# A change to a kernel

A Trainium2 kernel in raw Bass. Each change is traced through the code before it is run; then its result is given, and at the end why.

## The inputs

From the reference program:

~~~python
kernel_name = 'mk_decoder_postln_d1_seqx_r4_be1f2b'
~~~

The reference program's inputs, by name, type and shape:

~~~text
x: float32 [16, 128, 256]
ctx_1024: float32 [16, 128, 256]
L0_attn_Wq: float32 [256, 256]
L0_attn_bq: float32 [256]
L0_attn_Wk: float32 [256, 256]
L0_attn_bk: float32 [256]
L0_attn_Wv: float32 [256, 256]
L0_attn_bv: float32 [256]
L0_attn_Wo: float32 [256, 256]
L0_attn_bo: float32 [256]
L0_attn_ln_g: float32 [256]
L0_attn_ln_b: float32 [256]
L0_xattn_Wq: float32 [256, 256]
L0_xattn_bq: float32 [256]
L0_xattn_Wk: float32 [256, 256]
L0_xattn_bk: float32 [256]
L0_xattn_Wv: float32 [256, 256]
L0_xattn_bv: float32 [256]
L0_xattn_Wo: float32 [256, 256]
L0_xattn_bo: float32 [256]
L0_ffn_wg1: float32 [256, 64]
L0_ffn_bg1: float32 [64]
L0_ffn_wg2: float32 [64, 8]
L0_ffn_w_in: float32 [8, 256, 512]
L0_ffn_w_out: float32 [8, 512, 256]
~~~

## The kernel

This version passes the check below. Parts that the changes do not touch are left out, as marked.

~~~python
from contextlib import ExitStack
import numpy as np
import concourse.bass as bass
from concourse import mybir
f32 = mybir.dt.float32
f16 = mybir.dt.float16
bf16 = mybir.dt.bfloat16
ACT = mybir.ActivationFunctionType
ALU = mybir.AluOpType
AX = mybir.AxisListType
NB, S, D = 16, 128, 256
NH, DH = 16, 16
NE, HID, G = 8, 512, 64
P = 128
# ... lines 15 to 20 left out
EARLY = 10
HALVES = 2
TW = HALVES * P
MAXT = (2 * NB * S + NE * (TW - 1)) // TW
FULL = -(-(2 * S * EARLY - NE * (TW - 1)) // TW)
NX = 7
CAP = NB * S + TW
RW = D + 6
RB, RG, RI = D, D + 2, D + 4
# ... lines 30 to 35 left out
def decoder_layer(nc, x, ctx, wpack, rows, vecs, wg1, bg1, wg2, w_in, w_out, out):
    bkt = nc.dram_tensor("bkt", (NE * CAP + TW, RW), f32).ap()
    parts = nc.dram_tensor("parts", (SPARE + 2 * NB * S, D), f32).ap()
    es = ExitStack()
    with es:
        def sb(name, shape, dt=f32):
            return es.enter_context(nc.sbuf_tensor(name, shape, dt))
        def pair(name, shape, dt=f32):
            return [sb(f"{name}{i}", shape, dt) for i in range(2)]
        def sem(name):
            return es.enter_context(nc.semaphore(name))
# ... lines 47 to 58 left out
        weights = sb("weights", [P, 4096])
        wh = weights[:, 0:KC * NHL // 2].bitcast(f16).rearrange("p (k n) -> p k n", k=KC)
        wl = weights[:, KC * NHL // 2:KC * NHL].bitcast(f16).rearrange("p (k n) -> p k n", k=KC)
        wf = weights[:, KC * NHL:KC * (NHL + NFL)].rearrange("p (k n) -> p k n", k=KC)
        scratch = sb("scratch", [P, 4096])
        stage = scratch[:, 0:KC * NHL].rearrange("p (k n) -> p k n", k=KC)
        XC = pair("XC", [P, 2 * KC, P])
        XCTh = pair("XCTh", [P, 2 * KC, P], f16)
        XCTl = pair("XCTl", [P, 2 * KC, P], f16)
        XB = pair("XB", [P, D])
        QV = pair("QV", [P, 2 * D])
        qmax = pair("qmax", [P, NH])
        QS = pair("QS", [P, D])
        QE = pair("QE", [P, D])
        qsum = pair("qsum", [P, NH])
        qrec = pair("qrec", [P, NH])
        kmax = pair("kmax", [P, KC])
# ... lines 76 to 78 left out
        krec = pair("krec", [P, KC])
        QKT = pair("QKT", [P, 2 * KC, P])
        ST = pair("ST", [P, KC, P])
        OT = pair("OT", [P, KC, P])
# ... lines 83 to 86 left out
        R = pair("R", [P, 2, D])
        R1, R2 = ([r[:, k, :] for r in R] for k in range(2))
        X1 = pair("X1", [P, D])
        X1T = pair("X1T", [P, KC, P])
        K2 = pair("K2", [P, KC, P])
        V2 = pair("V2", [P, NH, 32])
# ... lines 93 to 100 left out
        NT = pair("NT", [P, 2, KC, P])
        O2T = [t[:, 0, :, :] for t in NT]
        REC = sb("REC", [P, NB, RW])
        X2T = pair("X2T", [P, KC, P])
        rows_all = sb("rows_all", [P, NB, D])
        EX = [rows_all[:, 8 * p:8 * p + 8, :].rearrange("q b d -> q (b d)")
              .rearrange("q (u j t) -> q u j t", u=4, j=4) for p in range(2)]
        TX = [rows_all[:].rearrange("p b d -> p (b d)")[:, HALVES * RW * k:HALVES * RW * (k + 1)]
              .rearrange("p (f w) -> p f w", f=HALVES) for k in range(NX)]
        XR = [scratch[:, EARLY * P + D * k:EARLY * P + D * (k + 1)] for k in range(3)] + [sb("XR3", [P, D])[:]]
# ... lines 111 to 115 left out
        GG = scratch[0:G, 0:EARLY * P].rearrange("g (b t) -> g b t", t=P)
# ... lines 117 to 122 left out
        second = sb("second", [P, NB])
        LG = sb("LG", [P, EARLY, NE])
        PLC = sb("PLC", [P, EARLY + 1, NE])
        lower = sb("lower", [P, NE, NE])
        along_i = sb("along_i", [P, 32], mybir.dt.int32)
        along = sb("along", [P, 32])
# ... lines 129 to 131 left out
        spare_i = sb("spare_i", [P, MAXT, HALVES], mybir.dt.int32)
        spare_f = sb("spare_f", [P, MAXT, HALVES])
        down8 = sb("down8", [P, NE])
# ... lines 135 to 140 stand in the diff
        selh = sb("selh", [P, NB + 1, NE], f16)
        over = sb("over", [P, NE, NE])
# ... lines 143 to 148 left out
        end = sb("end", [P, NE])
# ... lines 150 to 153 left out
        dest = sb("dest", [P, 2, NB], mybir.dt.int32)
        pad = sb("pad", [P, NE], mybir.dt.int32)
        spot = HALVES * RW * NX
        free = rows_all[:].rearrange("p b d -> p (b d)")[:, spot:]
        passed = free[:, 0:MAXT * (NE + 1)].rearrange("p (t e) -> p t e", e=NE + 1)
        gate = free[:, 208:208 + 4 * MAXT].rearrange("p (t v f) -> p t v f", v=2, f=HALVES)
        home = free[:, 304:304 + 2 * MAXT].bitcast(mybir.dt.int32).rearrange("p (t f) -> p t f", f=HALVES)
        texp_f = sb("texp_f", [P, MAXT])
        down_f = sb("down_f", [P, MAXT])
        base_f = sb("base_f", [P, MAXT])
        texp = sb("texp", [P, MAXT], mybir.dt.int32)
        base = sb("base", [P, MAXT], mybir.dt.int32)
        mine = sb("mine", [P, HALVES, 2])
        picked = sb("picked", [P, 2, HALVES, 2])
# ... lines 168 to 170 left out
        EWF = [scratch[:, 2048 + 1024 * p:3072 + 1024 * p] for p in range(2)]
        TXh = [t[:].bitcast(f16).rearrange("p (c t) -> p c t", c=KC) for t in (QS[0], QS[1])]
        TXl = [t[:].bitcast(f16).rearrange("p (c t) -> p c t", c=KC) for t in (XB[0], XB[1])]
        HF = [scratch[:, 1024 * k:1024 * k + 1024].rearrange("p (h t) -> p h t", h=HC) for k in range(2)]
        HH = [t[:].bitcast(f16).rearrange("p (h t) -> p h t", h=HC) for t in QV]
        HL = [t[:].rearrange("p k d -> p (k d)").bitcast(f16).rearrange("p (h t) -> p h t", h=HC) for t in R]
        Y = [t[:].rearrange("p c t -> p (c t)").rearrange("p (f d) -> p f d", f=HALVES) for t in QKT]
# ... lines 178 to 182 left out
        bank = [es.enter_context(nc.psum_tensor(f"bank{i}", [P, 512], f32)) for i in range(8)]
# ... lines 184 to 190 left out
        s_prep = sem("s_prep")
# ... lines 192 to 209 left out
        s_nat, s_mx, s_mT_ps, s_mT = sem("s_nat"), sem("s_mx"), sem("s_mT_ps"), sem("s_mT")
        s_sc, s_ex, s_pv = sem("s_sc"), sem("s_ex"), sem("s_pv")
        s_ln, s_rec, s_nt, s_two, s_o2T = sem("s_ln"), sem("s_rec"), sem("s_nt"), sem("s_two"), sem("s_o2T")
        s_ao2, s_r2, s_x2, s_x2T, s_x2sb = sem("s_ao2"), sem("s_r2"), sem("s_x2"), sem("s_x2T"), sem("s_x2sb")
        s_gg, s_l_ps = sem("s_gg"), sem("s_l_ps")
        s_gh, s_gcp = sem("s_gh"), sem("s_gcp")
        s_ewld = [sem(f"s_ewld{q}") for q in range(2)]
        s_sel, s_cnt_ps, s_spare = sem("s_sel"), sem("s_cnt_ps"), sem("s_spare")
        s_lcp, s_pcp = sem("s_lcp"), sem("s_pcp")
# ... lines 219 to 225 stand in the diff
        s_yld = [sem(f"s_yld{g}") for g in range(NB // GT)]
        s_blank = sem("s_blank")
        s_ewh, s_ewl, s_up, s_hf = sem("s_ewh"), sem("s_ewl"), sem("s_up"), sem("s_hf")
        s_hh, s_hl, s_dn = sem("s_hh"), sem("s_hl"), sem("s_dn")
        s_put = [[sem(f"s_put{k}{f}") for f in range(HALVES)] for k in range(2)]
        s_fst, s_fve, s_frs = sem("s_fst"), sem("s_fve"), sem("s_frs")
        s_fy, s_outs = sem("s_fy"), sem("s_outs")
        s_fadd, s_fnm = sem("s_fadd"), sem("s_fnm")
# ... lines 234 to 240 stand in the diff
        def split3(pe, dst, a_h, a_l, b_h, b_l, n=KC):
            for c in range(n):
# ... lines 243 to 245 left out
        def one(word, emit):
            step, b = word.split(":")
            emit(step, int(b), int(b) % 2, int(b) // 2)
        def pipeline(head, order, emit, tail):
# ... lines 250 to 256 stand in the diff
            for word in tail.split():
                one(word, emit)
        block = es.enter_context(nc.Block())
        @block.sync
        def _(sp):
            sp.dma_start(vec[:], vecs).then_inc(s_vec_ld, 16)
            sp.dma_start(stage[:, :, 0:512], wpack[:, :, 0:512]).then_inc(s_w_ld[0], 16)
            def load(half, p):
                sp.dma_start(XC[p][:, 0:KC, :].rearrange("p k d -> p (k d)"), x_v[half, p]).then_inc(s_xld[p], 16)
                sp.dma_start(XC[p][:, KC:2 * KC, :].rearrange("p k d -> p (k d)"), ctx_v[half, p]).then_inc(s_cld[p], 16)
            load(0, 0)
            sp.dma_start(stage[:, :, CK:CK + D], wpack[:, :, CK:CK + D]).then_inc(s_w_ld[1], 16)
            sp.dma_start(rowb[:, RQV:RQV + 2 * D], rows[RQV:RQV + 2 * D].partition_broadcast(P)).then_inc(s_rows_ld, 16)
            load(0, 1)
# ... lines 271 to 279 left out
            def rows_of(first):
                return bkt[first, :].rearrange("(p f) w -> p f w", f=HALVES)
            blanks = blank[:].unsqueeze(1).to_broadcast([P, HALVES, RW])
            sp.wait_ge(s_blank, 4)
            sp.dma_start(rows_of(slice(NE * CAP, NE * CAP + TW)), blanks).then_inc(s_spare, 16)
            def emit(step, b, p, half):
                if step == "load" and past(b, 2):
                    sp.wait_ge(s_xcT, b - 1)
                    sp.wait_ge(s_xb, b - 1)
                    load(half, p)
                if step == "weights" and b >= 2:
                    if b >= 4:
                        sp.wait_ge(s_ewl, b - 3)
                    else:
                        sp.wait_ge(s_wsp_l, KC * 3)
# ... lines 295 to 301 stand in the diff
                first = sp.value_load(base[0:1, t:t + 1], min_val=0, max_val=NE * CAP)
                sp.dma_start(TX[t % NX], rows_of(bass.ds(first, TW))).then_inc(s_tld[t % NX], 16)
            sp.wait_ge(s_spare, 16)
            sp.wait_ge(s_pv, 4 * NB)
            sp.wait_ge(s_tables, 1)
            sp.wait_ge(s_scat[0], 16 * 2 * EARLY)
# ... lines 308 to 316 stand in the diff
            for t in range(FULL, MAXT):
                tile_load(t)
            for f in range(HALVES):
# ... lines 320 to 331 left out
        def _(pool):
# ... lines 333 to 339 left out
            for p in range(2):
                pool.memset(NM[p][:], 0.0).then_inc(s_cst, 1)
                pool.memset(V2[p][:], 0.0).then_inc(s_cst, 1)
# ... lines 343 to 363 left out
            pool.memset(blank[:, 0:RB], 0.0).then_inc(s_blank, 1)
            pool.memset(blank[:, RG:RW], 0.0).then_inc(s_blank, 1)
            pool.memset(blank[:, RB:RG], -1.0).then_inc(s_blank, 1)
            pool.iota(along_i[:], [[1, 32]], base=0, channel_multiplier=0).then_inc(s_cst, 1)
            pool.iota(ids_i[:], [[P, NB], [NB * S, 2]], base=SPARE, channel_multiplier=1).then_inc(s_cst, 1)
            pool.iota(spare_i[:], [[TW, MAXT], [P, HALVES]], base=0, channel_multiplier=1).then_inc(s_cst, 1)
# ... lines 370 to 377 left out
            def norm(n, p, b, src, dst, signal):
                power(n, p, b)
                pool.wait_ge(s_cstb, 6)
# ... lines 381 to 393 stand in the diff
                    if past(b, 2):
                        pool.wait_ge(s_qe, b - 1)
                    pool.tensor_tensor(QS[p][:].rearrange("p (h d) -> p h d", h=NH),
                                       QV[p][:, 0:D].rearrange("p (h d) -> p h d", h=NH),
                                       qmax[p][:].unsqueeze(2).to_broadcast([P, NH, DH]),
                                       ALU.subtract).then_inc(s_qs, 1)
                if step == "qn":
                    pool.wait_ge(s_qrec, b + 1)
                    pool.tensor_tensor(QE[p][:].rearrange("p (h d) -> p h d", h=NH),
                                       QE[p][:].rearrange("p (h d) -> p h d", h=NH),
                                       qrec[p][:].unsqueeze(2).to_broadcast([P, NH, DH]),
                                       ALU.mult).then_inc(s_qn, 1)
                if step == "xb":
# ... lines 407 to 410 left out
                    pool.tensor_tensor(XB[p][:], XC[p][:, 0:KC, :].rearrange("p k d -> p (k d)"), rowb[:, RO:RO + D], ALU.add)\
                        .then_inc(s_xb, 1)
                if step == "pw0":
# ... lines 414 to 416 left out
                if step == "n1":
# ... lines 418 to 420 left out
                    norm(1, p, b, R1[p], X1[p][:], s_x1)
                if step == "x1b":
# ... lines 423 to 428 left out
                    pool.tensor_tensor(XR[b % 4], X1[p][:], rowb[:, RO2:RO2 + D], ALU.add)\
                        .then_inc(s_x1b, 1)
                if step == "nr":
                    pool.wait_ge(s_cstb, 6)
                    pool.wait_ge(s_nt, b + 1)
                    pool.tensor_scalar(NT[p][:, 1, :, :], NT[p][:, 1, :, :], -1.0, 2.0, ALU.mult, ALU.add).then_inc(s_two, 1)
                    pool.wait_ge(s_two, b + 1)
                    pool.tensor_tensor(O2T[p], O2T[p], NT[p][:, 1, :, :], ALU.mult).then_inc(s_o2T, 1)
                if step == "pw2":
# ... lines 438 to 451 stand in the diff
                    pool.wait_ge(s_y, 2 * t + f + 1)
                    pool.nop(nofuse=True)
                    pool.indirect_dma_start(parts, bass.IndirectOffsetOnAxis(ap=home[:, t, f:f + 1], axis=0),
# ... lines 455 to 457 left out
            def sum_of_choices(g):
                rows = slice(GT * g, GT * g + GT)
                pool.wait_ge(s_yld[g], 32)
                pool.tensor_tensor(rows_all[:, rows, :], PT[0][:, rows, :], PT[1][:, rows, :], ALU.add).then_inc(s_fadd, 1)
# ... lines 462 to 468 left out
        def _(act):
            act.preload_act_table_set("natural_log_exp_and_others")
            def weights_high(q):
                cols = (slice(0, 512), slice(512, 768), slice(768, 1280))[q]
                act.wait_ge(s_w_ld[q], 16)
                act.activation(wh[:, :, cols], stage[:, :, cols], ACT.Copy, scale=PSCALE).then_inc(s_wsp_h, 1)
            weights_high(0)
            def gate_hidden(lo, hi):
                at = lo % EARLY
                act.wait_ge(s_gcp, hi)
                act.wait_ge(s_g_ld, 48)
                act.activation(GG[:, at:at + hi - lo, :], GG[:, at:at + hi - lo, :], ACT.Gelu,
                               bias=bg1_c[:], scale=2.0).then_inc(s_gg, 1)
            def copy(dst, src, signal, scale=1.0):
                act.activation(dst, src, ACT.Copy, scale=scale).then_inc(signal, 1)
            def emit(step, b, p, half):
# ... lines 485 to 518 left out
                if step == "OT":
# ... lines 520 to 522 left out
                    copy(OT[p][:], chunks(bank[B_O], KC), s_oT)
                if step == "X1T":
# ... lines 525 to 527 left out
                    copy(X1T[p][:], chunks(bank[B_X1], KC), s_x1sb)
                if step == "K2":
# ... lines 530 to 532 left out
                    for c in range(KC):
                        act.activation(K2[p][:, c, :], bank[B_KV][:, c * P:(c + 1) * P], ACT.Identity,
                                       bias=vec[:, VK2 + c:VK2 + c + 1], scale=1.0 / PSCALE).then_inc(s_k2, 1)
                if step == "V2":
# ... lines 537 to 539 left out
                    copy(V2[p][:].rearrange("p (i q) w -> p i (q w)", q=2).rearrange("p i (x d) -> p i x d", d=DH)[:, :, 0:4:3, :],
                         bank[B_KV][:, D:2 * D].rearrange("p (i q d) -> p i q d", q=2, d=DH), s_v2, 1.0 / PSCALE)
                if step == "QM0":
                    act.wait_ge(s_q2_ps, b + 1)
                    if past(b, 2):
                        act.wait_ge(s_sc, 4 * b - 4)
# ... lines 546 to 555 stand in the diff
                        act.wait_ge(s_sc, 4 * b - 4)
                    copy(MT[p][:], bank[B_MT][:, 0:P // 2].bitcast(bf16), s_mT)
# ... lines 558 to 564 left out
                if step == "lns":
                    act.wait_ge(s_pv, 4 * b + 4)
                    act.activation(LS[p][:], bank[B_PV][:, D:2 * D].rearrange("p (c t) -> p c t", c=KC), ACT.Ln).then_inc(s_ln, 1)
                if step == "rec":
                    act.wait_ge(s_ln, b + 1)
                    if past(b, 2):
                        act.wait_ge(s_nt, b - 1)
# ... lines 572 to 577 stand in the diff
                    act.activation(LE[:, rows, :], L[:, rows, :], ACT.Exp).then_inc(s_le, 1)
                if step == "second":
                    act.wait_ge(s_gap, b + 1)
                    rows = (slice(0, EARLY), slice(EARLY, NB))[b]
                    act.activation(second[:, rows], gap[:, rows], ACT.Exp).then_inc(s_second, 1)
                if step == "lcp":
                    act.wait_ge(s_l_ps, 1)
                    copy(LG[:].rearrange("p b e -> p (b e)"), LGP[0], s_lcp)
                if step == "pcp":
                    act.wait_ge(s_cnt_ps, 1)
                    copy(PLC[:].rearrange("p b e -> p (b e)"), PLP[0], s_pcp)
                if step == "X2T":
# ... lines 590 to 592 left out
                    copy(X2T[p][:], chunks(bank[B_X2], KC), s_x2sb)
                if step == "gcp":
                    act.wait_ge(s_gh, b + 1)
# ... lines 596 to 611 stand in the diff
                act.wait_ge(s_tT, t + 1)
                if t >= 2:
                    act.wait_ge(s_up, t - 1)
                copy(TXh[t % 2], chunks(bank[6 + t % 2], KC, TW), s_tTh)
            def hidden(t):
# ... lines 617 to 620 left out
                for g in range(2):
                    for dst, signal in ((HF, s_hf), (HH, s_hh)):
                        act.activation(dst[t % 2][:, 2 * g:2 * g + 2, :], chunks(bank[2 * (t % 2) + g], 2, TW),
# ... lines 624 to 632 left out
            for f in range(HALVES):
# ... lines 634 to 645 left out
        def _(dve):
            chain = [0]
            def small(op):
                chain[0] += 1
                op.then_inc(s_prep, 1)
                dve.wait_ge(s_prep, chain[0])
# ... lines 652 to 681 left out
            def stats(n, p, b, src):
# ... lines 683 to 690 left out
                dve.tensor_scalar(veps[n][p][:], mv[n][p][:, 1:2], grow, grow * EPS, ALU.mult, ALU.add).then_inc(s_ve[n], 1)
# ... lines 692 to 694 left out
            def choice(g, k):
                rows = groups[g]
                n = rows.stop - rows.start
                if g == 0:
                    dve.wait_ge(s_lcp, 1)
# ... lines 700 to 714 left out
                else:
                    dve.tensor_tensor(selh[:, rows, :], sel[:, 0, rows, :], sel[:, 1, rows, :], ALU.add).then_inc(s_sel, 1)
# ... lines 717 to 723 left out
            def second_gate(g):
                rows = groups[g]
                dve.wait_ge(s_second, g + 1)
                dve.tensor_tensor(REC[:, rows, RG + 1], second[:, rows], REC[:, rows, RG], ALU.mult).then_inc(s_rec_ok, 1)
            def destinations(g):
                rows = groups[g]
                n = rows.stop - rows.start
                if g == 0:
                    dve.wait_ge(s_pcp, 1)
# ... lines 733 to 736 left out
                small(dve.tensor_tensor(at_row[:, rows, :], place[:, 0:n, :], ecap[:].unsqueeze(1).to_broadcast([P, n, NE]), ALU.add))
                small(dve.tensor_tensor(spick[:, :, rows, :], sel[:, :, rows, :],
                                        at_row[:, rows, :].unsqueeze(1).to_broadcast([P, 2, n, NE]), ALU.mult))
                small(dve.tensor_reduce(dest_f[:, :, rows], spick[:, :, rows, :], AX.X, ALU.add))
                dve.tensor_copy(dest[:, :, rows], dest_f[:, :, rows]).then_inc(s_dest, 1)
                if g == 1:
                    small(dve.tensor_copy(total[:], place[:, n, :]))
                    dve.tensor_tensor(pad[:], total[:], ecap[:], ALU.add).then_inc(s_pad, 1)
            def over_steps(sizes, first, op):
                small(dve.tensor_tensor(over[:], sizes.unsqueeze(2).to_broadcast([P, NE, NE]),
                                        steps[:, first:first + NE].unsqueeze(1).to_broadcast([P, NE, NE]), op))
                small(dve.tensor_reduce(ntile[:], over[:], AX.X, ALU.add))
            def starts(first):
                small(dve.tensor_tensor(ahead[:], lower[:], ntile[:].unsqueeze(1).to_broadcast([P, NE, NE]), ALU.mult))
                small(dve.tensor_reduce(start[:], ahead[:], AX.X, ALU.add))
                if first:
                    small(dve.tensor_scalar(start[:], start[:], float(first), None, ALU.add))
            def tables(lo, hi):
                n = hi - lo
                small(dve.tensor_tensor(end[:], start[:], ntile[:], ALU.add))
                small(dve.tensor_tensor(passed[:, lo:hi, 0:NE], end[:].unsqueeze(1).to_broadcast([P, n, NE]),
                                        along[:, lo:hi].unsqueeze(2).to_broadcast([P, n, NE]), ALU.is_le))
                small(dve.tensor_reduce(texp_f[:, lo:hi], passed[:, lo:hi, 0:NE], AX.X, ALU.add))
                small(dve.tensor_scalar(down_f[:, lo:hi], texp_f[:, lo:hi], -1.0, float(NE), ALU.mult, ALU.add))
                small(dve.tensor_scalar(texp[:, lo:hi], texp_f[:, lo:hi], float(NE - 1), None, ALU.min))
                small(dve.scalar_tensor_tensor(origin[:, 0:NE], start[:], -float(TW), ecap[:], ALU.mult, ALU.add))
                if lo:
                    small(dve.scalar_tensor_tensor(origin[:, 0:NE], used[:], float(TW), origin[:, 0:NE], ALU.mult, ALU.add))
                small(dve.tensor_tensor(passed[:, lo:hi, :], along[:, 0:NE + 1].unsqueeze(1).to_broadcast([P, n, NE + 1]),
                                        texp_f[:, lo:hi].unsqueeze(2).to_broadcast([P, n, NE + 1]), ALU.is_equal))
                small(dve.tensor_tensor(passed[:, lo:hi, :], passed[:, lo:hi, :],
                                        origin[:].unsqueeze(1).to_broadcast([P, n, NE + 1]), ALU.mult))
                small(dve.tensor_reduce(base_f[:, lo:hi], passed[:, lo:hi, :], AX.X, ALU.add))
                small(dve.tensor_tensor(base_f[:, lo:hi], base_f[:, lo:hi], steps[:, lo:hi], ALU.add))
                dve.tensor_scalar(base[:, lo:hi], base_f[:, lo:hi], float(NE * CAP), None, ALU.min).then_inc(s_tables, 1)
            def full_tiles():
                over_steps(PLC[:, EARLY, :], 1, ALU.is_ge)
                starts(0)
                tables(0, FULL)
                small(dve.tensor_scalar(room[:], start[:], -1.0, float(FULL), ALU.mult, ALU.add))
                small(dve.tensor_scalar(room[:], room[:], 0.0, None, ALU.max))
                small(dve.tensor_tensor(used[:], room[:], ntile[:], ALU.min))
            def other_tiles():
                over_steps(total[:], 0, ALU.is_gt)
                small(dve.tensor_tensor(ntile[:], ntile[:], used[:], ALU.subtract))
                starts(FULL)
                tables(FULL, MAXT)
            def emit(step, b, p, half):
                first = isinstance(b, int) and b == 0
                if step == "XCTl":
                    dve.wait_ge(s_xcTh, b + 1)
                    dve.tensor_tensor(XCTl[p][:], chunks(bank[B_XC], 2 * KC), XCTh[p][:], ALU.subtract).then_inc(s_xcTl, 1)
# ... lines 789 to 796 left out
                if step == "qvsb":
# ... lines 798 to 803 left out
                    dve.scalar_tensor_tensor(QV[p][:], bank[B_QV][:, :], 1.0 / PSCALE, rowb[:, RQV:RQV + 2 * D],
                                             ALU.mult, ALU.add).then_inc(s_qv_sb, 1)
                if step == "kmax":
# ... lines 807 to 809 left out
                    dve.tensor_reduce(kmax[p][:], chunks(bank[B_KK], KC), AX.X, ALU.max).then_inc(s_km, 1)
                    dve.wait_ge(s_km, 2 * b + 1)
                    dve.scalar_tensor_tensor(kmax[p][:], kmax[p][:], 1.0 / PSCALE, vec[:, VK:VK + KC],
                                             ALU.mult, ALU.add).then_inc(s_km, 1)
# ... lines 814 to 816 left out
                    dve.tensor_tensor(knb[p][:], vec[:, VK:VK + KC], kmax[p][:], ALU.subtract).then_inc(s_knb, 1)
# ... lines 818 to 821 left out
                if step == "qsum":
                    dve.wait_ge(s_qe, b + 1)
                    dve.tensor_reduce(qsum[p][:], QE[p][:].rearrange("p (h d) -> p h d", h=NH), AX.X,
                                      ALU.add).then_inc(s_qsum, 1)
# ... lines 826 to 828 left out
                    dve.reciprocal(qrec[p][:], qsum[p][:]).then_inc(s_qrec, 1)
                if step == "krec":
                    dve.wait_ge(s_ke, 2 * b + 2)
                    dve.reciprocal(krec[p][:], ksum[p][:]).then_inc(s_krec, 1)
# ... lines 833 to 860 left out
                if step == "QM1":
# ... lines 862 to 864 left out
                    for q in range(2):
                        dve.tensor_scalar(QM[p][:, 1, q, :], bank[B_Q2B][:, 0:P], mask2[:, q:q + 1],
                                          bq2m[:, q, 1:2], ALU.mult, ALU.add).then_inc(s_qm1, 1)
                    if first:
                        constants()
                if step[:-1] == "mx":
# ... lines 871 to 874 left out
                    dve.tensor_reduce(NM[p][:, u, 0:4], chunks(bank[NAT_BANK[u]], 4), AX.X, ALU.max,
                                      negate=True).then_inc(s_mx, 1)
# ... lines 877 to 884 left out
                if step == "R2":
# ... lines 886 to 889 left out
                    dve.tensor_tensor(R2[p], bank[B_AO2][:, 0:D], XR[b % 4], ALU.add).then_inc(s_r2, 1)
                if step == "ewl" and b >= 2:
# ... lines 892 to 894 left out
                if step == "s2":
                    dve.wait_ge(s_r2, b + 1)
                    stats(2, p, b, R2[p])
                if step == "nr":
                    dve.wait_ge(s_nt, b + 1)
                    dve.tensor_scalar(NT[p][:, 1, :, :], NT[p][:, 1, :, :], -1.0, 2.0, ALU.mult, ALU.add).then_inc(s_two, 1)
                    dve.wait_ge(s_two, b + 1)
                    dve.tensor_tensor(O2T[p], O2T[p], NT[p][:, 1, :, :], ALU.mult).then_inc(s_o2T, 1)
                if step == "n2":
                    dve.wait_ge(s_rs[2], b + 1)
                    dve.wait_ge(s_x2, b)
                    dve.tensor_scalar(REC[:, b, 0:D], R2[p], mv[2][p][:, 0:1], rstd[2][p][:], ALU.subtract, ALU.mult).then_inc(s_x2, 1)
                if step in ("choice1", "choice2"):
                    choice(b, int(step[-1]) - 1)
                if step == "gate1":
                    first_gate(b)
                if step == "gate2":
                    second_gate(b)
                if step == "dest":
# ... lines 914 to 926 stand in the diff
                if t >= 2:
                    dve.wait_ge(s_up, t - 1)
                dve.tensor_tensor(TXl[t % 2], chunks(bank[6 + t % 2], KC, TW), TXh[t % 2], ALU.subtract).then_inc(s_tTl, 1)
# ... lines 930 to 938 left out
            def whose(t):
                rows = TX[t % NX]
                small(dve.tensor_scalar(mine[:], rows[:, :, RB:RB + 2], down_f[:, t:t + 1], None, ALU.is_equal))
                small(dve.tensor_tensor(picked[:], rows[:, :, RG:RG + 4].rearrange("p f (v k) -> p v f k", v=2),
                                        mine[:].unsqueeze(1).to_broadcast([P, 2, HALVES, 2]), ALU.mult))
                small(dve.tensor_reduce(gate[:, t, :, :], picked[:], AX.X, ALU.add))
                dve.tensor_tensor(home[:, t, :], gate[:, t, 1, :], spare_f[:, t, :], ALU.max).then_inc(s_home, 1)
            def gated(t):
                dve.wait_ge(s_dn, t + 1)
                for f in range(HALVES):
                    if t >= 2:
                        dve.wait_ge(s_put[t % 2][f], 16 * (t // 2))
                    dve.scalar_tensor_tensor(Y[t % 2][:, f, :], bank[4 + t % 2][:, f * D:(f + 1) * D],
                                             gate[:, t, 0, f:f + 1], TX[t % NX][:, f, 0:D],
                                             ALU.mult, ALU.add).then_inc(s_y, 1)
# ... lines 954 to 971 left out
            for g in range(NB // GT):
# ... lines 973 to 984 left out
                dve.tensor_scalar(fve[:, rows], fmv[:, rows, 1], EPS, None, ALU.add).then_inc(s_fve, 1)
# ... lines 986 to 989 left out
        def _(pe):
# ... lines 991 to 1001 left out
            def full(dst, a, b):
# ... lines 1003 to 1015 left out
            def gate_logits(lo, hi, signal):
                g = lo >= EARLY
                at = EARLY * g
                ps = LGP[g]
                for b in range(lo, hi):
                    last = pe.matmul(ps[:, (b - at) * NE:(b - at + 1) * NE], GG[:, b % EARLY, :], wg2_f[:],
                                     start=True, stop=True)
                if signal:
                    last.then_inc(s_l_ps, 1)
# ... lines 1025 to 1027 left out
            def counts(g):
                lo, hi = (0, EARLY, NB)[g], (0, EARLY, NB)[g + 1]
# ... lines 1030 to 1040 left out
            def emit(step, b, p, half):
# ... lines 1042 to 1053 left out
                if step == "qv":
# ... lines 1055 to 1064 left out
                    token_major(bank[B_QV][:, :], CQV, 2 * D, XCTh[p], XCTl[p]).then_inc(s_qv_ps, 1)
                if step == "kk":
# ... lines 1067 to 1073 left out
                    feature_major(bank[B_KK], CK, XCTh[p], XCTl[p]).then_inc(s_k_ps, 1)
# ... lines 1075 to 1085 left out
                if step == "mean":
                    pe.wait_ge(s_wo_fold, KC)
                    pe.wait_ge(s_bo_fold, 1)
                    full(bank[B_AO][:, D:2 * D], lambda c: mean[:], lambda c: wf[:, c, FO:FO + D]).then_inc(s_mean_ps, 1)
# ... lines 1090 to 1110 left out
                if step == "st":
# ... lines 1112 to 1120 left out
                if step == "oT":
# ... lines 1122 to 1134 left out
                if step == "ao":
                    if first:
                        pe.wait_ge(s_wo_mid, KC)
# ... lines 1138 to 1144 stand in the diff
                    full(bank[B_AO][:, 0:D], lambda c: OT[p][:, c, :], lambda c: wf[:, c, FO:FO + D]).then_inc(s_ao_ps, 1)
                if step == "x1T":
# ... lines 1147 to 1152 left out
                if step == "q2":
# ... lines 1154 to 1156 left out
                    if counted:
                        through(s_mx, 4, 4, b - 1)
# ... lines 1159 to 1162 left out
                    for f in range(KC):
                        last = full(bank[(B_Q2, B_Q2B)[f]][:, 0:P], lambda c: wf[:, c, FQ2 + f * P:FQ2 + (f + 1) * P],
                                    lambda c: X1T[p][:, c, :])
                    last.then_inc(s_q2_ps, 1)
                if step == "nat":
                    pe.wait_ge(s_k2, 2 * b + 2)
                    pe.wait_ge(s_qm0, 2 * b + 2)
                    pe.wait_ge(s_qm1, 2 * b + 2)
                    through(s_ke, 2, 2, b + 2)
# ... lines 1172 to 1179 stand in the diff
                        through(s_qkT, 1, 1, b + 1)
                        through(s_qv_sb, 1, 1, b + 2)
# ... lines 1182 to 1188 left out
                if step == "mT":
                    if first:
                        pe.wait_ge(s_cstb, 2)
                    pe.wait_ge(s_mx, 4 * b + 4)
                    through(s_mx, 4, 4, b)
# ... lines 1194 to 1198 left out
                if step == "sc":
# ... lines 1200 to 1216 left out
                    for c in range(KC):
                        for u in range(4):
                            last = pe.matmul(bank[SC_BANK[u]][:, 2 * c * P:2 * (c + 1) * P], K2[p][rows32(u), c, :],
# ... lines 1220 to 1222 left out
                                last.then_inc(s_sc, 1)
                if step == "pv":
# ... lines 1225 to 1230 stand in the diff
                    for c in range(KC):
                        for q in range(2):
                            for u in range(4):
                                pe.matmul(bank[B_PV][rows32(u), c * P:(c + 1) * P], V2[p][:, 8 * c + 2 * u + q, :],
# ... lines 1235 to 1241 left out
                if step == "ao2":
# ... lines 1243 to 1247 left out
                    full(bank[B_AO2][:, 0:D], lambda c: O2T[p][:, c, :], lambda c: wf[:, c, FO2:FO2 + D]).then_inc(s_ao2, 1)
                if step == "x2T":
                    pe.wait_ge(s_x2, b + 1)
                    through(s_qkT, 1, 1, b + 5)
                    if counted:
                        through(s_mx, 4, 1, b + 3)
# ... lines 1254 to 1256 left out
                    turn(bank[B_X2], lambda c: REC[:, b, c * P:(c + 1) * P], KC).then_inc(s_x2T, 1)
                if step == "gh":
# ... lines 1259 to 1261 left out
                    through(s_mx, 4, 3, b + 3)
                    if counted:
# ... lines 1264 to 1286 stand in the diff
                    pe.wait_ge(s_tTl, t - 1)
                for f in range(HALVES):
                    for c in range(KC):
                        last = pe.transpose(bank[6 + t % 2][:, c * TW + f * P:c * TW + (f + 1) * P],
                                            TX[t % NX][:, f, c * P:(c + 1) * P], ident[:])
                last.then_inc(s_tT, 1)
            def expert_of(t):
                if t == FULL:
                    pe.wait_ge(s_tables, 2)
                return pe.value_load(texp[0:1, t:t + 1], min_val=0, max_val=NE - 1)
            def up(t, e):
# ... lines 1298 to 1301 left out
                wi_h, wi_l = (EW_v[:, e, lo, 0, :].rearrange("p (k h) -> p k h", k=KC) for lo in range(2))
                for h in range(HC):
                    last = split3(pe, bank[2 * (t % 2) + h // 2][:, h % 2 * TW:(h % 2 + 1) * TW],
# ... lines 1305 to 1307 left out
            def down(t, e):
# ... lines 1309 to 1312 left out
                wo_h, wo_l = (EW_v[:, e, lo, 1, :].rearrange("p (k d) -> p k d", k=HC) for lo in range(2))
# ... lines 1314 to 1366 left out
~~~

## The check

Each version is built for the chip and then run in the instruction-level simulator with its race detector on. The run must end, and the outputs must be finite and agree with the reference within bounds. A version can fail by a data race, a semaphore race, a deadlock, NaN or inf, wrong values, a read of memory that it has not written, or a refusal by the build. The simulator fills memory that was never written with NaN and refuses most reads of bytes that still belong to an earlier tile.

## Change 1, to the kernel above

~~~diff
--- before.py
+++ after.py
@@ -135,6 +135,8 @@
         before = sb("before", [P, P], f16)
         ones = sb("ones", [P, P], f16)
         blank = sb("blank", [P, RW])
+        blank2 = scratch[:, 2048:2048 + HALVES * RW]
+        blank2_v = blank2.rearrange("p (f w) -> p f w", f=HALVES)
         rest = sb("rest", [P, NB, NE])
         score = sb("score", [P, NB, NE])
         sel = sb("sel", [P, 2, NB, NE])
@@ -219,7 +221,7 @@
         s_off, s_gap, s_le, s_second = sem("s_off"), sem("s_gap"), sem("s_le"), sem("s_second")
         s_rec_ok, s_dest, s_home = sem("s_rec_ok"), sem("s_dest"), sem("s_home")
         s_scat = [sem(f"s_scat{g}") for g in range(2)]
-        s_pad, s_padded = sem("s_pad"), sem("s_padded")
+        s_pad, s_padded, s_blank2 = sem("s_pad"), sem("s_padded"), sem("s_blank2")
         s_tld = [sem(f"s_tld{k}") for k in range(NX)]
         s_tT, s_tTh, s_tTl = sem("s_tT"), sem("s_tTh"), sem("s_tTl")
         s_y, s_tables = sem("s_y"), sem("s_tables")
@@ -234,7 +236,7 @@
         B_XC, B_QV, B_KK, B_QK, B_ST, B_O, B_S0, B_AO, B_X1, B_KV = 4, 0, 7, 0, 1, 3, 4, 6, 3, 2
         B_Q2, B_Q2B, B_MT, B_PV, B_AO2, B_X2, B_GH, B_BO2, B_FOLD = 5, 0, 5, 7, 1, 0, 6, 5, 6
         NAT_BANK, SC_BANK = (0, 7, 6, 5), (2, 1, 4, 3)
-        LGP = [bank[6][:, 256:256 + EARLY * NE], bank[5][:, 0:(NB - EARLY) * NE]]
+        LGP = [bank[7][:, 0:EARLY * NE], bank[5][:, 0:(NB - EARLY) * NE]]
         PLP = [bank[6][:, 256:256 + (EARLY + 1) * NE], bank[4][:, 0:(NB - EARLY + 1) * NE]]
         def past(row, back):
             return not isinstance(row, int) or row >= back
@@ -250,7 +252,7 @@
             steps = [(word[:-2], int(word[-1])) for word in order.split()]
             for word in head.split():
                 one(word, emit)
-            for i in range(3, NB + 1):
+            for i in range(3, NB - 1):
                 for step, lag in steps:
                     if 0 <= i - lag < NB + 2 * (step in ("weights", "ewh", "ewl")):
                         emit(step, i - lag, (i - lag) % 2, (i - lag) // 2)
@@ -295,7 +297,7 @@
                     sp.dma_start(EWF[p].rearrange("p (k n) -> p k n", k=(KC, HC)[p]), (w_in, w_out)[p][half - 1])\
                       .then_inc(s_ewld[p], 16)
             pipeline("load:2 weights:2",
-                     "load/0 weights/0", emit, "weights:17")
+                     "load/0 weights/0", emit, "load:15 weights:15 weights:16 weights:17")
             def tile_load(t):
                 if t >= NX:
                     sp.wait_ge(s_y, 2 * (t - NX) + 2)
@@ -308,9 +310,10 @@
             for t in range(FULL):
                 tile_load(t)
             sp.wait_ge(s_pad, 1)
+            sp.wait_ge(s_blank2, 3)
             for e in range(NE):
                 behind = sp.value_load(pad[0:1, e:e + 1], min_val=0, max_val=NE * CAP - TW)
-                sp.dma_start(rows_of(bass.ds(behind, TW)), blanks).then_inc(s_padded, 16)
+                sp.dma_start(rows_of(bass.ds(behind, TW)).rearrange("p f w -> p (f w)"), blank2).then_inc(s_padded, 16)
             sp.wait_ge(s_tables, 2)
             sp.wait_ge(s_scat[1], 16 * 2 * (NB - EARLY))
             sp.wait_ge(s_padded, 16 * NE)
@@ -381,13 +384,12 @@
                 pool.wait_ge(s_rs[n], b + 1)
                 pool.tensor_scalar(dst, src, mv[n][p][:, 0:1], rstd[n][p][:], ALU.subtract, ALU.mult).then_inc(signal, 1)
             def scatter(n):
-                for i in range(2 * n, 2 * n + 2):
-                    b, k = i // 2, i % 2
-                    pool.wait_ge(s_rec_ok, (b >= EARLY) + 1)
-                    pool.wait_ge(s_dest, (b >= EARLY) + 1)
-                    pool.nop(nofuse=True)
-                    pool.indirect_dma_start(bkt, bass.IndirectOffsetOnAxis(ap=dest[:, k, b:b + 1], axis=0), REC[:, b, :], None)\
-                        .then_inc(s_scat[b >= EARLY], 16)
+                b, k = n // 2, n % 2
+                pool.wait_ge(s_rec_ok, (b >= EARLY) + 1)
+                pool.wait_ge(s_dest, (b >= EARLY) + 1)
+                pool.nop(nofuse=True)
+                pool.indirect_dma_start(bkt, bass.IndirectOffsetOnAxis(ap=dest[:, k, b:b + 1], axis=0), REC[:, b, :], None)\
+                    .then_inc(s_scat[b >= EARLY], 16)
             def emit(step, b, p, half):
                 if step == "qs":
                     pool.wait_ge(s_qmax, b + 1)
@@ -438,14 +440,16 @@
                     power(2, p, b)
                 if step == "n2":
                     norm(2, p, b, R2[p], REC[:, b, 0:D], s_x2)
-                if step == "scatter":
+                if step == "sc":
                     scatter(b)
             pipeline("qs:0 xb:0 qn:0 qs:1 xb:1 qn:1 pw0:0 n1:0 qs:2 xb:2 x1b:0",
                      "pw0/2 qn/1 n1/2 xb/0 x1b/2 n2/5 nr/4 qs/0", emit,
-                     "pw0:15 n1:15 x1b:15 nr:13 n2:12 scatter:0 scatter:1 n2:13 scatter:2 scatter:3 scatter:4 scatter:5 pw2:14 "
-                     "scatter:6 scatter:7 pw2:15 scatter:8 scatter:9")
-            for b in range(EARLY, NB):
-                scatter(b)
+                     "pw0:13 qn:14 n1:13 xb:15 x1b:13 n2:10 nr:11 qs:15 "
+                     "pw0:14 qn:15 n1:14 x1b:14 n2:11 nr:12 "
+                     "sc:0 sc:1 pw0:15 sc:2 sc:3 n1:15 sc:4 x1b:15 sc:5 sc:6 pw2:12 sc:7 sc:8 sc:9 pw2:13 sc:10 sc:11 sc:12 sc:13 "
+                     "pw2:14 sc:14 sc:15 sc:16 sc:17 pw2:15 sc:18 sc:19")
+            for n in range(2 * EARLY, 2 * NB):
+                scatter(n)
             def put(t):
                 pool.wait_ge(s_home, t + 1)
                 for f in range(HALVES):
@@ -546,10 +550,6 @@
                     for q in range(2):
                         act.activation(QM[p][:, 0, q, :], bank[B_Q2][:, 0:P], ACT.Identity,
                                        bias=bq2m[:, q, 0:1], scale=mask2[:, q:q + 1]).then_inc(s_qm0, 1)
-                    if b == EARLY + 3:
-                        for g in range(3):
-                            emit("gelu", g, 0, 0)
-                        act.preload_act_table_set("natural_log_exp_and_others")
                 if step == "MTc":
                     act.wait_ge(s_mT_ps, b + 1)
                     if past(b, 2):
@@ -572,6 +572,8 @@
                     act.activation(RS[p][:], LS[p][:], ACT.Exp, scale=-1.0).then_inc(s_rec, 1)
                 if step == "gelu":
                     gate_hidden(*((0, 4), (4, 8), (8, 10), (10, 14), (14, 16))[b])
+                if step == "back":
+                    act.preload_act_table_set("natural_log_exp_and_others")
                 if step == "exps":
                     act.wait_ge(s_off, b + 1)
                     rows = (slice(0, EARLY), slice(EARLY, NB))[b]
@@ -596,16 +598,18 @@
                     if b >= EARLY:
                         act.wait_ge(s_l_ps, 1)
                     copy(GG[:, b % EARLY, :], bank[B_GH][0:G, 0:P], s_gcp)
-                    if b == EARLY:
-                        emit("lcp", 0, 0, 0)
                 if step == "ewh" and b >= 2:
                     act.wait_ge(s_ewld[p], 8 * b - 8 * p)
                     act.activation(EW_v[:, half - 1, 0, p, :], EWF[p], ACT.Copy, scale=WSCALE).then_inc(s_ewh, 1)
-            pipeline("XCTh:0 wh:1 XCTh:1 wh:2 qe:0 ke:0 gw:0 qkT:0 qe:1 ke:1 OT:0 K2:0 V2:0 XCTh:2 qkT:1 qe:2 ke:2 X1T:0 OT:1 ewh:2 QM0:0",
-                     "ex0/4 ex1/4 ex2/4 ex3/4 XCTh/0 qkT/1 X2T/6 K2/2 X1T/2 MTc/3 V2/2 lns/4 rec/4 ewh/0 "
+            pipeline("XCTh:0 wh:1 XCTh:1 wh:2 qe:0 ke:0 gw:0 qkT:0 qe:1 ke:1 OT:0 K2:0 V2:0 XCTh:2 qkT:1 qe:2 ke:2 X1T:0 OT:1 QM0:0",
+                     "ex0/4 ex1/4 ex2/4 ex3/4 XCTh/0 qkT/1 X2T/6 K2/2 X1T/2 MTc/3 V2/2 lns/4 rec/4 ewh/1 "
                           "gcp/6 OT/1 qe/0 ke/0 QM0/2", emit,
-                     "ex0:13 ex1:13 ex2:13 ex3:13 exps:0 X2T:11 K2:15 X1T:15 V2:15 lns:13 MTc:14 rec:13 QM0:15 gcp:11 second:0 pcp:0 "
-                     "ewh:17 ex0:14 ex1:14 ex2:14 ex3:14 lns:14 MTc:15 rec:14 X2T:12 ex0:15 ex1:15 ex2:15 ex3:15 X2T:13 gcp:12 "
+                     "ex0:11 ex1:11 ex2:11 ex3:11 XCTh:15 qkT:14 X2T:9 K2:13 X1T:13 MTc:12 V2:13 lns:11 rec:11 ewh:14 gcp:9 OT:14 "
+                     "qe:15 ke:15 QM0:13 gelu:0 gelu:1 gelu:2 back:0 lcp:0 "
+                     "ex0:12 ex1:12 ex2:12 ex3:12 exps:0 qkT:15 X2T:10 K2:14 X1T:14 MTc:13 V2:14 second:0 lns:12 rec:12 gcp:10 OT:15 "
+                     "pcp:0 QM0:14 ewh:15 "
+                     "ex0:13 ex1:13 ex2:13 ex3:13 X2T:11 K2:15 X1T:15 V2:15 lns:13 MTc:14 rec:13 QM0:15 gcp:11 ewh:16 "
+                     "ex0:14 ex1:14 ex2:14 ex3:14 lns:14 MTc:15 rec:14 X2T:12 ewh:17 ex0:15 ex1:15 ex2:15 ex3:15 X2T:13 gcp:12 "
                      "lns:15 rec:15 gcp:13 X2T:14 gelu:3 gcp:14 X2T:15 gcp:15 gelu:4 exps:1 second:1")
             act.preload_act_table(ACT.Gelu)
             def tile_high(t):
@@ -914,13 +918,21 @@
                     destinations(b)
                 if step == "full":
                     full_tiles()
+                if step == "blank":
+                    dve.memset(blank2_v[:, :, 0:RB], 0.0).then_inc(s_blank2, 1)
+                    dve.memset(blank2_v[:, :, RB:RG], -1.0).then_inc(s_blank2, 1)
+                    dve.memset(blank2_v[:, :, RG:RW], 0.0).then_inc(s_blank2, 1)
                 if step == "other":
                     other_tiles()
             pipeline("XCTl:0 wl:1 qvsb:0 qmax:0 kmax:0 bofold:0 XCTl:1 wl:2 qsum:0 krec:0 masks:0 qvsb:1 qmax:1 kmax:1 womid:0 STm:0 qsum:1 krec:1 s0:0 R1:0 s1:0 XCTl:2 STm:1 qvsb:2 qmax:2 kmax:2 qsum:2 krec:2 s0:1 R1:1 s1:1 QM1:0",
-                     "mx0/3 mx1/3 mx2/3 mx3/3 XCTl/0 R2/5 s2/5 ewl/1 STm/1 O2T/4 qvsb/0 qmax/0 s0/1 kmax/0 "
+                     "mx0/3 mx1/3 mx2/3 mx3/3 XCTl/0 R2/5 s2/5 ewl/2 STm/1 O2T/4 qvsb/0 qmax/0 s0/1 kmax/0 "
                           "QM1/2 R1/1 qsum/0 s1/1 krec/0", emit,
-                     "choice1:0 mx0:14 mx1:14 mx2:14 mx3:14 choice2:0 QM1:15 R2:12 O2T:13 s2:12 gate1:0 dest:0 gate2:0 mx0:15 mx1:15 "
-                     "mx2:15 mx3:15 ewl:16 R2:13 s2:13 O2T:14 nr:14 R2:14 s2:14 n2:14 ewl:17 O2T:15 nr:15 R2:15 s2:15 n2:15 full:0 "
+                     "mx0:12 mx1:12 mx2:12 mx3:12 XCTl:15 R2:10 s2:10 ewl:13 STm:14 O2T:11 qvsb:15 qmax:15 s0:14 kmax:15 QM1:13 R1:14 "
+                     "qsum:15 s1:14 krec:15 "
+                     "mx0:13 mx1:13 mx2:13 mx3:13 choice1:0 choice2:0 R2:11 s2:11 ewl:14 STm:15 O2T:12 gate1:0 s0:15 dest:0 gate2:0 "
+                     "QM1:14 R1:15 s1:15 "
+                     "mx0:14 mx1:14 mx2:14 mx3:14 QM1:15 R2:12 O2T:13 nr:13 s2:12 ewl:15 n2:12 mx0:15 mx1:15 mx2:15 mx3:15 "
+                     "R2:13 s2:13 O2T:14 nr:14 n2:13 full:0 R2:14 s2:14 ewl:16 n2:14 O2T:15 nr:15 R2:15 s2:15 n2:15 ewl:17 blank:0 "
                      "choice1:1 choice2:1 gate1:1 dest:1 gate2:1 other:0")
             def tile_low(t):
                 dve.wait_ge(s_tTh, t + 1)
@@ -1138,7 +1150,7 @@
                     pe.wait_ge(s_oT, b + 1)
                     through(s_gcp, 1, 1, b - 5)
                     if b - 5 == EARLY:
-                        pe.wait_ge(s_lcp, 1)
+                        pe.wait_ge(s_pcp, 1)
                     if counted:
                         through(s_mx, 4, 3, b - 2)
                         through(s_r1, 1, 1, b - 1)
@@ -1172,8 +1184,6 @@
                     through(s_r1, 1, 1, b + 1)
                     if counted:
                         through(s_gcp, 1, 1, b - 4)
-                        if b == NB - 1:
-                            pe.wait_ge(s_pcp, 1)
                         through(s_mT, 1, 1, b - 1)
                         through(s_mx, 4, 4, b - 1)
                         through(s_nt, 1, 1, b - 2)
@@ -1225,6 +1235,8 @@
                     pe.wait_ge(s_v2, b + 1)
                     pe.wait_ge(s_ex, 4 * b + 4)
                     through(s_mx, 4, 2, b + 1)
+                    if b == 12:
+                        pe.wait_ge(s_lcp, 1)
                     if counted:
                         through(s_ke, 2, 2, b + 3)
                         through(s_nt, 1, 1, b - 1)
@@ -1264,23 +1276,24 @@
                         through(s_gcp, 1, 1, b - 1)
                         through(s_r1, 1, 1, b + 4)
                     full(bank[B_GH][0:G, 0:P], lambda c: wg1_f[:, c, :], lambda c: X2T[p][:, c, :]).then_inc(s_gh, 1)
-                    if b == EARLY:
-                        pe.wait_ge(s_gg, 3)
-                        gate_logits(0, EARLY, True)
                 if step == "lg":
-                    pe.wait_ge(s_gg, 4 + b)
-                    gate_logits(*((10, 14, False), (14, 16, True))[b])
+                    if b == 0:
+                        pe.wait_ge(s_mx, 4 * 13 + 2)
+                    pe.wait_ge(s_gg, 3 + b)
+                    gate_logits(*((0, 10, True), (10, 14, False), (14, 16, True))[b])
                 if step == "cnt":
                     if b == 0:
-                        pe.wait_ge(s_gcp, EARLY + 2)
+                        pe.wait_ge(s_gcp, EARLY + 1)
                     counts(b)
                 if step == "cntpre":
                     counts_of_early()
             pipeline("xcT:0 qv:0 kk:0 bo:0 xcT:1 bo2:0 qv:1 kk:1 qk:0 mean:0 kv2:0 st:0 oT:0 ao:0 xcT:2 qk:1 st:1 qv:2 kk:2 x1T:0 oT:1 ao:1 q2:0 kv2:1 nat:0",
                      "xcT/0 qk/1 ao2/5 x1T/2 x2T/6 pv/4 mT/3 st/1 qv/0 gh/6 oT/1 kk/0 q2/2 ao/1 sc/3 nat/2 "
                          "kv2/1", emit,
-                     "x2T:11 x1T:15 pv:13 mT:14 q2:15 ao2:12 gh:11 cnt:0 sc:14 nat:15 ao2:13 pv:14 mT:15 x2T:12 sc:15 gh:12 "
-                     "ao2:14 x2T:13 pv:15 gh:13 x2T:14 ao2:15 gh:14 cntpre:0 lg:0 x2T:15 gh:15 lg:1 cnt:1")
+                     "xcT:15 qk:14 ao2:10 x1T:13 x2T:9 pv:11 mT:12 st:14 qv:15 gh:9 oT:14 kk:15 q2:13 ao:14 sc:12 nat:13 qk:15 lg:0 kv2:14 "
+                     "ao2:11 x1T:14 x2T:10 pv:12 mT:13 st:15 gh:10 oT:15 cnt:0 q2:14 ao:15 sc:13 nat:14 kv2:15 "
+                     "x2T:11 x1T:15 pv:13 mT:14 q2:15 ao2:12 gh:11 sc:14 nat:15 ao2:13 pv:14 mT:15 x2T:12 sc:15 gh:12 "
+                     "ao2:14 x2T:13 pv:15 gh:13 x2T:14 ao2:15 gh:14 cntpre:0 lg:1 x2T:15 gh:15 lg:2 cnt:1")
             def tile_turn(t):
                 pe.wait_ge(s_tld[t % NX], 16 * (t // NX + 1))
                 if t >= 2:
~~~

### Trace

1. The diff, hunk by hunk.
 - `blank2`: columns 2048:2572 of `scratch`, inside `EWF[0]`.
 - New semaphore `s_blank2`.
 - `LGP[0]` moves from bank 6 to bank 7, columns 0:80.
 - `pipeline` loop ends at i=14 instead of 16.
 - SP tail gains load:15 and weights:15, 16, 17. Pads wait on `s_blank2` 3 and read `blank2`.
 - Pool `scatter(n)` issues one DMA; the step becomes `sc`; the tail is rewritten.
 - ACT: gelu, back and lcp become tail words; ewh lag 0 becomes 1; the tail is rewritten.
 - DVE: new step `blank`, ewl lag 1 becomes 2, `full:0` moves earlier, nr:13, n2:12 and n2:13 are added.
 - PE: `ao` waits `s_pcp`, `nat` loses its wait, `pv` 12 waits `s_lcp`, `lg` has three groups, cnt:0 is earlier.

2. Does the shorter loop drop an iteration? PE i=15 is written out as xcT:15, qk:14, ao2:10 through nat:13 and kv2:14. Row i=16 is qk:15, ao2:11 through nat:14 and kv2:15. Pool, ACT and DVE likewise list lags for 15 and 16. Nothing is lost in the printed strings.

3. Weight loads. ewh/1 gives ewh:2 at i=3 and ewh:13 at i=14; the tail has 14, 15, 16, 17. ewl/2 gives 2 to 12, then 13 to 17. `sp.wait_ge(s_ewl, b - 3)` at b=4 needs ewl:2, issued by DVE at i=4. load:5 follows it and is first needed at i=5. At the end, weights:17 needs s_ewl 14, which is ewl:15, ahead of ewl:16 and 17. ewh:17 therefore gets its data. No cycle.

4. Scatter counts. sc:0 to sc:19 each appear once, so `s_scat[0]` reaches 320 = `16 * 2 * EARLY`. `range(20, 32)` gives 192 for the second. These match the SP waits.

5. Could `s_two` be raised by DVE nr:13 before Pool nr:12, so that Pool's wait for 13 passes on the wrong increment? R2:12 precedes nr:13 on DVE and needs ao2:12, which needs O2T 12 from Pool nr:12. The order holds. n2:12 on DVE has `dve.wait_ge(s_x2, b)`, which orders it after Pool n2:11, and pw2:12 stands in Pool's tail.

6. Bank 7 for the logits. lg:0 waits `4 * 13 + 2` = 54, which is mx1 of batch 13, the reader of nat:13's `NAT_BANK[1]` = 7. kk:15's readers kmax:15 and ke:15 lie earlier: DVE kmax:15 before mx1:13, ACT ke:15 before gelu:2. The next writer of bank 7, pv:12, has `pe.wait_ge(s_lcp, 1)`. The gg waits 3, 4 and 5 match gelu:2, 3 and 4. gcp:10 reuses `GG` column 0 behind `s_l_ps` 1. This closes.

7. Bank 6 for counts. gh:10, then cnt:0 behind s_gcp 11 and the choice; pcp:0 reads it. ao:15 waits `s_pcp`, and b-5 == 10 holds at 15. nat:15 comes after ao:15, so its removed wait is covered.

8. Deadlock around the early choice? lg:0 needs gelu:2 (after QM0:13) and mx1:13, both reachable after nat:13. Then lcp:0, choice, exps:0, X2T:10, gh:10, gcp:10, oT:15, cnt:0, OT:15, pcp:0, dest:0, gate2:0 and Pool sc:0. second:0 stands before rec:12, while gate1:0 follows O2T:12, so it matters whether `s_gap` is raised in choice or in first_gate. Those lines are left out, so this stays open and is not counted.

9. `blank2`. Columns 2048:2572 are last loaded by weights:16 and read by ewh:16 and ewl:16. `blank:0` follows ewl:17 on DVE, and the low half needs the ACT high half first. XR ends at 1280+768 = 2048. The three memsets cover 0:256, 256:258 and 258:262, with -1 in the expert ids. The [128, 524] shape matches the rearranged rows. The SP wait of 3 covers all of them.

10. `full:0` has moved from after n2:15 to between n2:13 and R2:14. What does it write? `tables(0, FULL)`, with FULL = ceil((2560-2040)/256) = 3, writes `passed[:, 0:3, :]`. `passed` lies in `free`, which starts at `spot` = 2*262*7 = 3668 of `rows_all`; three rows of 9 are columns 3668:3695.

11. Who else holds those bytes? `EX` for p=1 is `rows_all[:, 8:16, :]`, columns 2048:4096. Offset 3668-2048 = 1620 is u=3 (from 1536), j=0, t=84 to 110. Batch 15 has p=1, so the ex3:15 block and the V product pv:15 use that part of the exponentials. SP guards the same tensor with `sp.wait_ge(s_pv, 4 * NB)` before tile loads, which confirms that rows_all is live until pv:15.

12. Is `full:0` ordered after pv:15 by something else? Before it, DVE passed R2:13, O2T:14, nr:14 and n2:13. O2T:14 needs rec:14, hence lns:14 and pv:14. pv:15 comes later on PE, after ao2:14 and x2T:13, and ao2:14 needs nr:14. `full_tiles` and `tables` wait only on `s_prep`, DVE's own chain. In the old tail O2T:15 preceded full:0 and carried pv:15.

13. Is it then ordered before ex3:15? ex0:15 to ex3:15 on ACT follow ewh:17 and need sc:15. sc:15 depends on mx:15 and MTc:15, both issued before or beside full:0. Nothing there waits for `s_tables` or a late `s_prep`. ewh:17 needs weights:17 behind ewl:15, also before full:0. DVE writes and rereads `passed` while ACT writes EX[1] and PE reads it, with no ordering either way. The Trainium skill's overview says that engines run in parallel and synchronize only through semaphores, so this hazard is real. The ex and pv operand lines are partly left out, but the EX definition and the pv guard fix the region.

14. Forecast. Bank moves, counters and `blank2` close. The unordered `passed` writes over EX[1] of batch 15 are present on every schedule, and the race detector should report them before any value comparison. The remaining alternative is a hang from the unseen `s_gap` placement.

Verdict before the run: it fails with a data race (chance of passing: 7 in 100).

### Result

The version failed with a data race.

~~~text
RaceCondition: Single-core race (core 0)
WRITE(rows_all) without proper synchronization with prior op WRITE(rows_all) which is Activation instruction #355, but this WRITE is only synchronized with Activation instructions through #349.
Prior Instruction I-2591 : ACT Activation wait:S[s_pv]>=56 out=[dt.float32@rows_all_set+3584:[[4096, 128], [1, 512]]] in=[dt.float32@bank3_set:[[512, 128], [1, 512]], 0, 0.25, 0] func=ActivationFunctionType.Exp  update:S[s_ex]++1
Current Instruction I-4232 : DVE TensorTensor wait:S[s_prep]>=31 out=[dt.float32@rows_all_set+3668:[[4096, 128], [9, 3], [1, 8]]] in=[dt.float32@end_set:[[8, 128], [0, 3], [1, 8]], dt.float32@along_set:[[32, 128], [1, 3], [0, 8]]] op=AluOpType.is_le  update:S[s_prep]++1
~~~

## Trying a fix

Steps 10 to 13 found this. `full:0` runs the `is_le` write of `passed` at `rows_all` column 3668 while batch 15's exponential (I-2591, `s_pv` >= 56, from column 3584) is unordered: DVE covers ACT only through #349, not #355. The write must follow `O2T:15`.

~~~diff
--- before.py
+++ after.py
@@ -933,5 +933,5 @@
                      "QM1:14 R1:15 s1:15 "
                      "mx0:14 mx1:14 mx2:14 mx3:14 QM1:15 R2:12 O2T:13 nr:13 s2:12 ewl:15 n2:12 mx0:15 mx1:15 mx2:15 mx3:15 "
-                     "R2:13 s2:13 O2T:14 nr:14 n2:13 full:0 R2:14 s2:14 ewl:16 n2:14 O2T:15 nr:15 R2:15 s2:15 n2:15 ewl:17 blank:0 "
+                     "R2:13 s2:13 O2T:14 nr:14 n2:13 R2:14 s2:14 ewl:16 n2:14 O2T:15 full:0 nr:15 R2:15 s2:15 n2:15 ewl:17 blank:0 "
                      "choice1:1 choice2:1 gate1:1 dest:1 gate2:1 other:0")
             def tile_low(t):
~~~

`lns:15` waits for `s_pv` 64, after every exponential and product of batch 15. `rec:15` follows it, and `O2T:15` likely waits for `s_rec` 16, as the old order required. `passed` is then free to write. `pv:15` and `rec:15` do not wait for `full:0`, so no cycle appears, and `used` is still ready before `other:0`. The failing run had already passed the early choice. A later fault near `blank:0` or the second choice remains possible. Chance of passing: 85 in 100.

The patched version passed the check.

The run confirms that `full:0` behind `O2T:15` closes the race and that no second fault shows in the simulator; the patched version was not run on a chip. This cures the fault, though `O2T:15`'s wait lies in left-out lines. It gives up the place before `R2:14`, but stays ahead of `n2:15`. "The write must follow `O2T:15`" is too strong: bytes outside `rows_all` would also do.

## Why change 1 failed

The deciding rule is in the Trainium skill's overview: engines run in parallel, and only semaphores order them. A step's place in DVE's own order orders it after work of ACT or PE only through the semaphore waits that DVE has passed by then, and the `s_prep` waits add nothing there, since DVE itself raises `s_prep`.

Before the change, `O2T:15` preceded `full:0` and very likely carried the order through rec:15 and lns:15, whose line is `act.wait_ge(s_pv, 4 * b + 4)`. A chip could be harmed too, since exponentials or tile tables could be overwritten (not run).

The trace in hindsight. Steps 10 to 13 decided it, and they hold. One detail of step 1 is false: SP's old tail already held `weights:17`, so the tail gains only `load:15`, `weights:15` and `weights:16`. This does not touch the verdict.

Step 8 left open where `s_gap` is raised, on left-out lines. The patched version keeps that part of the order and ends, so no hang follows. Its pass in the simulator also bears out the closings in steps 2 to 7 and 9, on bank moves, counters and `blank2`. Step 13 relied partly on left-out ex and pv lines, which the message supports for ACT. The PE read by pv:15 remains likely, since the message does not name it.

To carry over. When a step is moved earlier in an engine's order, list every buffer it reads or writes, resolve aliases to byte ranges, and check whether the steps it overtook carried the wait for another engine's conflicting access to those bytes (any access where the step writes, a write where it reads) or, in PSUM, for another engine's access of any kind, reads included, to the same bank and quadrant.
